# A change to a kernel

A Trainium2 kernel in raw Bass. Each change is traced through the code before it is run; then its result is given, and at the end why.

## The inputs

From the reference program:

~~~python
kernel_name = 'mk_decoder_postln_d1_seqx_r4_5c9d6a'
~~~

The reference program's inputs, by name, type and shape:

~~~text
x: float32 [16, 256, 256]
ctx_1024: float32 [16, 77, 256]
L0_attn_W_qkv: float32 [256, 768]
L0_attn_W_out: float32 [256, 256]
L0_xattn_Wq: float32 [256, 256]
L0_xattn_bq: float32 [256]
L0_xattn_Wk: float32 [256, 256]
L0_xattn_bk: float32 [256]
L0_xattn_Wv: float32 [256, 256]
L0_xattn_bv: float32 [256]
L0_xattn_Wo: float32 [256, 256]
L0_xattn_bo: float32 [256]
L0_ffn_router_w: float32 [256, 14]
L0_ffn_w1: float32 [14, 256, 512]
L0_ffn_b1: float32 [14, 512]
L0_ffn_w2: float32 [14, 512, 256]
L0_ffn_b2: float32 [14, 256]
~~~

## The kernel

This version passes the check below. Parts that the changes do not touch are left out, as marked.

~~~python
from contextlib import ExitStack
import concourse.bass as bass
import numpy as np
from concourse import mybir
P = 128
F32 = mybir.dt.float32
U32 = mybir.dt.uint32
I32 = mybir.dt.int32
ALU = mybir.AluOpType
ACT = mybir.ActivationFunctionType
AX = mybir.AxisListType.X
EPS = 1e-5
class Signal:
    def __init__(self, sem, per, unit=1):
        self.sem, self.per, self.unit = sem, per, unit
    def at(self, b, k=None):
        k = self.per - 1 if k is None else k
        return (b * self.per + (k + 1)) * self.unit
def wait(eng, sig, b, k=None):
    if isinstance(b, int) and b < 0:
        return
    eng.wait_ge(sig.sem, sig.at(b, k))
def decoder_layer(nc, x, ctx_in, w_qkv, w_out, wq, bq, wk, bk, wv, bv, wo, bo, router_w, w1, b1, w2, b2, out):
    B, S, D = x.shape
    K2 = ctx_in.shape[1]
    E, _, F = w1.shape
    H = 16
    DH = D // H
    SEG = 128
    NSEG = S // SEG
    KEYS = SEG // 2
    KC = D // P
    FC = F // P
    HH = H // KC
    NT = B * S // P
    TPB = S // P
    NTILE = NT + E - 1
    SCALE = float(DH) ** -0.5
    CH = -(-HH * K2 // P)
    LASTROWS = HH * K2 - (CH - 1) * P
    G0 = [min(c * P // (2 * K2), HH // 2 - 2) for c in range(CH)]
    assert (KC, NSEG, TPB, HH, DH, SEG // 2 * HH) == (2, 2, 2, 8, 16, 512) and 4 * K2 <= 512
    for g in range(HH // 2):
        lo, hi = 2 * g * K2 // P, (2 * (g + 1) * K2 - 1) // P
        assert hi == lo + 1 and all(0 <= g - G0[c] <= 1 for c in (lo, hi))
    with ExitStack() as top:
        def alloc(stack, name, shape, dt=F32):
            return stack.enter_context(nc.sbuf_tensor(name, shape, dt))
        def psum(name, shape):
            return top.enter_context(nc.psum_tensor(name, shape, F32))
        def signal(name, per, unit=1):
            return Signal(top.enter_context(nc.semaphore(name)), per, unit)
        ps_s = psum("ps_s", [P, 2, 512])
        ps_t = psum("ps_t", [P, 2, 512])
        ps_m = psum("ps_m", [P, 2, 512])
        ps_or = psum("ps_or", [P, 2, 512])
        ps_o, ps_r = ps_or[:, 0, :], ps_or[:, 1, :]
        w1s = alloc(top, "w1s", [P, E, KC, F])
        w2s = alloc(top, "w2s", [P, E, FC, D])
        logits = alloc(top, "logits", [P, NT, E])
        ident = alloc(top, "ident", [P, P])
        ones = alloc(top, "ones", [P, P])
        b1t = alloc(top, "b1t", [P, E * FC])
        eps = alloc(top, "eps", [P, 1])
        neg_half = alloc(top, "neg_half", [P, 1])
        with ExitStack() as part1:
            def sb1(name, shape, dt=F32):
                return alloc(part1, name, shape, dt)
            wqkv_s = sb1("wqkv_s", [P, KC, 3 * D])
            wout_s = sb1("wout_s", [P, KC, D])
            wT = sb1("wT", [P, 4, KC, D])
            router_s = sb1("router_s", [P, KC, E])
            bq_s = sb1("bq_s", [P, KC])
            bk_s = sb1("bk_s", [P, KC])
            bv_s = sb1("bv_s", [P, KC])
            bo_s = sb1("bo_s", [P, D])
            kmask = sb1("kmask", [P, HH])
            vmask = sb1("vmask", [P, CH, 64])
            xs = sb1("xs", [P, TPB, D])
            xres = sb1("xres", [P, TPB, D])
            xT = sb1("xT", [P, KC, S])
            xkT = sb1("xkT", [P, KC, NSEG, 2, KEYS])
            qT = sb1("qT", [P, KC, S])
            kT = sb1("kT", [P, KC, NSEG, KEYS])
            kblk = sb1("kblk", [P, KC, NSEG, HH, KEYS])
            vA = sb1("vA", [P, NSEG, D])
            prob = sb1("prob", [P, 2, 1024])
            probT = sb1("probT", [P, 2, 1024])
            mx = sb1("mx", [P, 2, H])
            den = sb1("den", [P, 2, H])
            rden = sb1("rden", [P, 2, H])
            rden_s = sb1("rden_s", [P, 2, H, DH])
            r_s = sb1("r_s", [P, 2 * P])
# ... lines 94 to 104 left out
            x1r = sb1("x1r", [P, TPB, D])
            x1T = sb1("x1T", [P, KC, S])
            qxT = sb1("qxT", [P, KC, S])
            ctx_s = sb1("ctx_s", [P, D])
# ... lines 109 to 112 left out
            x2s = sb1("x2s", [P, TPB, D])
            x2T = sb1("x2T", [P, KC, S])
        w_raw = [prob, probT]
        NG = NT * E
        XR = 4
        with ExitStack() as part2:
            def sb2(name, shape, dt=F32):
                return alloc(part2, name, shape, dt)
# ... lines 121 to 166 left out
        x2_dram = nc.dram_tensor("x2_rows", (B * S, D), F32, kind="Internal").ap()
# ... lines 168 to 179 left out
        UN = {"a": 2, "x": 4}
# ... lines 181 to 193 left out
        JN = {"xT": 2, "q": 2, "k": 1, "v": 2, "oa": 2, "x1T": 2, "ctxT": 1, "kx": 1, "qx": 2, "vx": 3, "ox": 2,
              "x2T": 2, "rt": 2}
        computed = {j: signal(f"computed_{j}", n) for j, n in JN.items()}
        taken = {j: signal(f"taken_{j}", n) for j, n in JN.items()}
# ... lines 198 to 208 left out
            part1_signals += group.values()
        pool2 = signal("pool2", 1)
        dve2 = signal("dve2", 1)
        exp2_done = signal("exp2_done", 1)
        counts_done = signal("counts_done", 1)
        hot_done = signal("hot_done", 1)
        entry_done = signal("entry_done", 1)
        hot_used = signal("hot_used", 1)
        table_done = signal("table_done", 1)
        table_ready = signal("table_ready", 1)
        f_names = ("idx_g_made", "idx_s_made", "xgT_done", "xgT_copied", "h_done", "h_copied", "hT_done", "gelu_done", "y_done",
                   "bias_added", "res_done", "st3_done", "mv3_done", "ve3_done", "rs3_done", "ln3_done")
        f = {n: signal(n, 1) for n in f_names}
        gathered = [signal(f"gathered{m}", 1, 16) for m in range(XR)]
        b2_loaded = [signal(f"b2_loaded{m}", 1, 16) for m in range(XR)]
        stored = [signal(f"stored{m}", 1, 16) for m in range(XR)]
        def wait_ring(eng, ring, g, m, behind=0):
            wait(eng, ring[(m - behind) % XR], g + (m - behind) // XR)
        def exists(b):
            return not isinstance(b, int) or 0 <= b < B
        JOBS = [
            [("ctxT", 0, 2), ("ox", 0, 3), ("kx", 0, 2), ("x1T", 1, 2)],
            [("qx", 0, 2), ("qx", 1, 2)],
            [("ox", 1, 3), ("vx", 0, 2), ("vx", 1, 2), ("vx", 2, 2)],
            [("oa", 0, 1), ("x2T", 0, 3), ("xT", 0, 0), ("xT", 1, 0), ("rt", 0, 3)],
            [("oa", 1, 1), ("q", 0, 0), ("q", 1, 0), ("k", 0, 0)],
            [("x2T", 1, 3), ("v", 0, 0), ("v", 1, 0), ("x1T", 0, 1), ("rt", 1, 3)],
        ]
        FLAT = [j for step in JOBS for j in step]
        assert len(FLAT) % 2 == 0
        UNITS = [("a", 0), ("a", 1), ("x", 0), ("x", 1), ("x", 2), ("x", 3)]
        LAG = {"a": 1, "x": 2}
        LAST_LAG = 3
        FIRST_FULL = LAST_LAG + 1
        def job_before(n, i):
            for back in range(2, 4 * len(FLAT), 2):
                m, it = (n - back) % len(FLAT), i + (n - back) // len(FLAT)
                if exists(it - FLAT[m][2]):
                    return FLAT[m][0], FLAT[m][1], it - FLAT[m][2]
            return None
        def unit_at(n, i):
            it = i + n // 6
            kind, k = UNITS[n % 6]
            return kind, k, it - LAG[kind], (n % 6) % 2
        def unit_before(n, i, by):
            for back in range(by, 24, by):
                u = unit_at(n - back, i)
                if exists(u[2]):
                    return u[:3]
            return None
        def wait_for(eng, signals, event):
            if event is not None:
                wait(eng, signals[event[0]], event[2], event[1])
        def bank_of(n):
            return ps_m[:, n % 2, 0:256]
        def jobs_of(step, i):
            start = sum(len(s) for s in JOBS[:step])
            for n, (job, k, lag) in enumerate(JOBS[step], start):
                if exists(i - lag):
                    yield n, job, k, i - lag
        block = top.enter_context(nc.Block())
        DVE_LEXP, DVE_ONEHOT, POOL2 = 3, 7, 4
        out_rows = out.rearrange("b s d -> (b s) d")
        def tail_of_part1(eng):
            for sig in part1_signals:
                wait(eng, sig, B - 1)
        N_LOADS = 12
        def for_tiles(eng, one, extra):
            first, last = 2 * XR, (NTILE - 2) // XR * XR
            for j in range(first):
                one(j, j // XR, j % XR)
            with eng.Fori(first // XR, last // XR) as g:
                for m in range(XR):
                    one(g * XR + m, g, m)
            for j in range(last, NTILE + extra):
                one(j, j // XR, j % XR)
        def loop_batches(eng, iteration):
            for i in range(FIRST_FULL):
                iteration(eng, i)
            with eng.Fori(FIRST_FULL, B) as i:
                iteration(eng, i)
            for i in range(B, B + LAST_LAG):
                iteration(eng, i)
        def settled(eng):
            eng.sem_inc(carried.sem, 1)
        def sp_iteration(sp, i):
            p, a, c, z = i, i - 1, i - 2, i - 3
            if exists(a):
                wait(sp, taken["oa"], a - 1, 1)
                sp.dma_start(xres[:], x_tiles(a)).then_inc(xres_loaded.sem, 16)
                wait(sp, computed["ctxT"], a - 1)
                sp.dma_start(ctx_s[0:K2, :], row_of(ctx_in, a)).then_inc(ctx_loaded.sem, 16)
            if exists(z):
                wait(sp, ln_done[2], z, 0)
                sp.dma_start(x2_tile(z, 0), x2s[:, 0, :]).then_inc(x2_stored[0].sem, 16)
                wait(sp, ln_done[2], z, 1)
                sp.dma_start(x2_tile(z, 1), x2s[:, 1, :]).then_inc(x2_stored[1].sem, 16)
            if not isinstance(i, int) or i < B - 1:
                wait(sp, computed["xT"], p)
                sp.dma_start(xs[:], x_tiles(p + 1)).then_inc(x_loaded.sem, 16)
        def row_of(t, b):
            if isinstance(b, int):
                return t[b]
            return t[bass.ds(b, 1)].rearrange("a s d -> (a s) d")
        def x_tiles(b):
            return row_of(x, b).rearrange("(t p) d -> p t d", p=P)
        def x2_tile(b, t):
            v = x2_dram.rearrange("(b t p) d -> b t p d", t=TPB, p=P)
            if isinstance(b, int):
                return v[b, t]
            return v[bass.ds(b, 1), t].rearrange("a p d -> (a p) d")
        def load_experts(sp, e):
            if isinstance(e, int):
                d1, d2, s1, s2 = w1s[:, e], w2s[:, e], w1[e], w2[e]
            else:
                d1 = w1s[:, bass.ds(e, 1)].rearrange("p a c f -> p (a c) f")
                d2 = w2s[:, bass.ds(e, 1)].rearrange("p a c f -> p (a c) f")
                s1 = w1[bass.ds(e, 1)].rearrange("a d f -> (a d) f")
                s2 = w2[bass.ds(e, 1)].rearrange("a d f -> (a d) f")
            sp.dma_start(d1, s1.rearrange("(c p) f -> p c f", p=P)).then_inc(experts_loaded.sem, 16)
            sp.dma_start(d2, s2.rearrange("(c p) d -> p c d", p=P)).then_inc(experts_loaded.sem, 16)
        @block.sync
        def _(sp):
            def load(dst, src):
                sp.dma_start(dst, src).then_inc(w_loaded.sem, 16)
            sp.dma_start(xs[:], x_tiles(0)).then_inc(x_loaded.sem, 16)
            load(wqkv_s[:], w_qkv.rearrange("(c p) n -> p c n", p=P))
            for n, w in enumerate((wq, wk, wv, wo)):
                raw = w_raw[n // 2][:, n % 2, 0:KC * D].rearrange("p (c d) -> p c d", c=KC)
                load(raw, w.rearrange("(c p) d -> p c d", p=P))
            load(wout_s[:], w_out.rearrange("(c p) n -> p c n", p=P))
            load(router_s[:], router_w.rearrange("(c p) n -> p c n", p=P))
            for dst, src in ((bq_s, bq), (bk_s, bk), (bv_s, bv)):
                with nc.allow_non_contiguous_dma("a bias of 256 values, by partition"):
                    load(dst[:], src.rearrange("(c p) -> p c", p=P))
            load(bo_s[:], bo.rearrange("(a d) -> a d", a=1).to_broadcast([P, D]))
            load(oTa[0:E * FC, 0, 0:P], b1.rearrange("e (c p) -> (e c) p", p=P))
            early = E - (B - 1 - FIRST_FULL)
            for i in range(FIRST_FULL):
                sp_iteration(sp, i)
                if i < early:
                    load_experts(sp, i)
            with sp.Fori(FIRST_FULL, B - 1) as i:
                sp_iteration(sp, i)
                load_experts(sp, i - (FIRST_FULL - early))
            for i in range(B - 1, B + LAST_LAG):
                sp_iteration(sp, i)
            sp.wait_ge(table_ready.sem, 2)
            def b2_load(j, g, m):
                e = sp.value_load(e_i[0:1, j:j + 1] if isinstance(j, int) else e_i[0:1, bass.ds(j, 1)],
                                  min_val=0, max_val=E - 1)
                wait(sp, f["bias_added"], j - XR)
                src = b2[bass.ds(e, 1), :].to_broadcast([P, D])
                sp.dma_start(b2r[:, m, :], src).then_inc(b2_loaded[m].sem, 16)
            for_tiles(sp, b2_load, 0)
        def transpose(dst, src):
            return nc.tensor.transpose(dst, src, ident[:])
        def pe_scores(pe, n, i):
            kind, k, b, par = unit_at(n, i)
            if not exists(b):
                return
            wait_for(pe, sub_done, unit_before(n, i, 1))
            if kind == "a":
                wait(pe, taken["q"], b)
                wait(pe, kblk_made, b)
                for h in range(KC):
                    last = nc.tensor.matmul(ps_s[:, h, :], qT[:, h, k * SEG:(k + 1) * SEG],
                                            kblk[:, h, k].rearrange("p h k -> p (h k)"), start=True, stop=True)
            else:
                wait(pe, taken["qx"], b)
                wait(pe, kxblk_made, b)
                t, h = k // 2, k % 2
                for q in range(2):
                    last = nc.tensor.matmul(ps_s[:, q, 0:4 * K2], qxT[:, h, t * P:(t + 1) * P],
                                            kxblk[:, h, 4 * q:4 * q + 4].rearrange("p h k -> p (h k)"),
                                            start=True, stop=True)
            last.then_inc(sc_done[kind].sem, 1)
        def pe_probT(pe, n, i):
            kind, k, b, par = unit_at(n, i)
            if not exists(b):
                return
            wait(pe, exp_done[kind], b, k)
            wait_for(pe, pT_copied, unit_before(n, i, 1))
            width = H * KEYS if kind == "a" else HH * K2
            for c in range(-(-width // P)):
                cols = min(P, width - c * P)
                last = transpose(ps_t[0:cols, c // 4, (c % 4) * P:(c % 4) * P + P],
                                 prob[:, par, c * P:c * P + cols])
            last.then_inc(pT_done[kind].sem, 1)
        def pe_attend(pe, n, i):
            kind, k, b, par = unit_at(n, i)
            if not exists(b):
                return
            wait_for(pe, norm_done, unit_before(n, i, 1))
            wait(pe, spread_done[kind], b, k)
            for h in range(KC if kind == "a" else 1):
                last = transpose(ps_r[:, h * P:(h + 1) * P],
                                 rden_s[:, par, h * HH:(h + 1) * HH].rearrange("p h d -> p (h d)"))
            last.then_inc(r_done[kind].sem, 1)
            wait(pe, pT_copied[kind], b, k)
            if kind == "a":
                wait(pe, taken["v"], b)
                for pair in range(H // 2):
                    g, h = pair % 4, pair // 4
                    last = nc.tensor.matmul(ps_o[32 * g:32 * g + 32, h * P:(h + 1) * P],
                                            vA[:, k, 32 * pair:32 * pair + 32],
                                            probT[:, par, pair * P:(pair + 1) * P], start=True, stop=True)
            else:
                wait(pe, taken["vx"], b)
                h = k % 2
                for part in range(2):
                    for g in range(HH // 2):
                        c = 2 * g * K2 // P + part
                        rows = LASTROWS if c == CH - 1 else P
                        off = 32 * (g - G0[c])
                        last = nc.tensor.matmul(ps_o[32 * g:32 * g + 32, 0:P], vX[0:rows, c, h, off:off + 32],
                                                probT[0:rows, par, c * P:(c + 1) * P],
                                                start=(part == 0), stop=(part == 1))
            last.then_inc(pv_done[kind].sem, 1)
        def pe_job(pe, n, job, k, b, i):
            dst = bank_of(n)
            wait_for(pe, taken, job_before(n, i))
            def project(lhs, rhs, dst=dst, width=D):
                for c in range(KC):
                    last = nc.tensor.matmul(dst[:, 0:width], lhs(c), rhs(c), start=(c == 0), stop=(c == KC - 1))
                return last
            cols = slice(k * P, (k + 1) * P)
            if job == "xT":
                wait(pe, x_loaded, b)
                for c in range(KC):
                    last = transpose(dst[:, c * P:(c + 1) * P], xs[:, k, c * P:(c + 1) * P])
            elif job == "x1T":
                wait(pe, ln_done[1], b, k)
                for c in range(KC):
                    last = transpose(dst[:, c * P:(c + 1) * P], x1[:, k, c * P:(c + 1) * P])
            elif job == "x2T":
                wait(pe, ln_done[2], b, k)
                for c in range(KC):
                    last = transpose(dst[:, c * P:(c + 1) * P], x2s[:, k, c * P:(c + 1) * P])
            elif job == "ctxT":
                wait(pe, ctx_loaded, b)
                for c in range(KC):
                    last = nc.tensor.transpose(dst[:, c * P:c * P + K2], ctx_s[0:K2, c * P:(c + 1) * P],
                                               ident[0:K2, 0:K2])
            elif job == "q":
                wait(pe, taken["xT"], b)
                last = project(lambda c: wqkv_s[:, c, cols], lambda c: xT[:, c, :])
            elif job == "k":
                for h in range(KC):
                    last = project(lambda c: wqkv_s[:, c, D + h * P:D + (h + 1) * P],
                                   lambda c: xkT[:, c, :, 0, :], dst[:, h * P:], P)
            elif job == "v":
                wait(pe, taken["xT"], b)
                last = project(lambda c: xkT[:, c, k].rearrange("p w k -> p (w k)"),
                               lambda c: wqkv_s[:, c, 2 * D:3 * D])
            elif job == "oa":
                wait(pe, norm_done["a"], b, k)
                last = project(lambda c: oTa[:, c, cols], lambda c: wout_s[:, c, :])
            elif job == "qx":
                wait(pe, taken["x1T"], b)
                last = project(lambda c: wT[:, 0, c, cols], lambda c: x1T[:, c, :])
            elif job == "kx":
                wait(pe, taken["ctxT"], b)
                for h in range(KC):
                    last = project(lambda c: wT[:, 1, c, h * P:(h + 1) * P],
                                   lambda c: ctxT3[:, c].rearrange("p r k -> p (r k)")[:, 0:P], dst[:, h * P:], P)
            elif job == "vx":
                wait(pe, taken["ctxT"], b)
                for m, ch in enumerate(range(2 * k, min(2 * k + 2, CH))):
                    off = ch * P % K2
                    last = project(
                        lambda c: ctxT3[:, c].rearrange("p r k -> p (r k)")[:, off:off + P],
                        lambda c: wT[:, 2, c].rearrange("p (h j) -> p h j", h=KC)[:, :, 32 * G0[ch]:32 * G0[ch] + 64],
                        dst[:, m * P:], P)
            elif job == "ox":
                wait(pe, norm_done["x"], b, 2 * k + 1)
                last = project(lambda c: oTx[:, c, cols], lambda c: wT[:, 3, c, :])
            elif job == "rt":
                wait(pe, taken["x2T"], b, k)
                last = project(lambda c: x2T[:, c, cols], lambda c: router_s[:, c, :], dst, E)
            last.then_inc(computed[job].sem, 1)
        def pe_iteration(pe, i):
            for s in range(6):
                pe_scores(pe, s, i)
                pe_probT(pe, s - 1, i)
                pe_attend(pe, s - 2, i)
                for n, job, k, b in jobs_of(s, i):
                    pe_job(pe, n, job, k, b, i)
        @block.tensor
        def _(pe):
            pe.wait_ge(w_loaded.sem, 16 * N_LOADS)
            pe.wait_ge(consts_ready.sem, 1)
            for n in range(4):
                raw = w_raw[n // 2][:, n % 2, 0:KC * D].rearrange("p (c d) -> p c d", c=KC)
                ps = (ps_s, ps_t)[n // 2][:, n % 2, :]
                for c in range(KC):
                    for r in range(KC):
                        last = transpose(ps[:, c * D + r * P:c * D + (r + 1) * P], raw[:, r, c * P:(c + 1) * P])
            nc.tensor.transpose(ps_o[:, 0:E * FC], oTa[0:E * FC, 0, 0:P],
                                ident[0:E * FC, 0:E * FC]).then_inc(wT_ready.sem, 1)
            pe.wait_ge(wT_drained.sem, 1)
            for c in range(KC):
                last = nc.tensor.matmul(ps_m[:, 0, 0:D], bv_s[:, c:c + 1].to_broadcast([P, P]), wT[:, 3, c, :],
                                        start=(c == 0), stop=(c == KC - 1))
            last.then_inc(wT_ready.sem, 1)
            pe.wait_ge(bo_ready.sem, 1)
            loop_batches(pe, pe_iteration)
            pe.wait_ge(pool2.sem, POOL2)
            pe.wait_ge(dve2.sem, DVE_ONEHOT)
            hot = onehot[:].rearrange("p t e -> p (t e)")
            nc.tensor.matmul(ps_s[:, 0, 0:NG], tri[:], hot, start=True, stop=True)
            nc.tensor.matmul(ps_s[:, 1, 0:NG], ones[:], hot, start=True, stop=True).then_inc(counts_done.sem, 1)
            pe.wait_ge(entry_done.sem, 1)
            for t in range(NT):
# ... lines 523 to 528 left out
            def gathered_rows(j, g, m):
                wait_ring(pe, gathered, g, m)
                wait(pe, f["xgT_copied"], j - 2)
                for c in range(KC):
                    last = transpose(ps_or[:, m % 2, c * P:(c + 1) * P], xg[:, m, c * P:(c + 1) * P])
                last.then_inc(f["xgT_done"].sem, 1)
            def expert_of(j):
                return pe.value_load(e_i[0:1, j:j + 1] if isinstance(j, int) else e_i[0:1, bass.ds(j, 1)],
                                     min_val=0, max_val=E - 1)
            def one(j, g, m):
                if not isinstance(j, int) or 1 <= j <= NTILE:
                    wait(pe, f["h_copied"], j - 1)
                    wait(pe, f["gelu_done"], j - 3)
# ... lines 542 to 544 left out
                    last.then_inc(f["hT_done"].sem, 1)
                if not isinstance(j, int) or j < NTILE:
                    e = expert_of(j)
                    wait(pe, f["xgT_copied"], j)
# ... lines 549 to 553 left out
                    last.then_inc(f["h_done"].sem, 1)
                if not isinstance(j, int) or j + 1 < NTILE:
                    gathered_rows(j + 1, g + (m + 1) // XR, (m + 1) % XR)
                if not isinstance(j, int) or 1 <= j <= NTILE:
# ... lines 558 to 566 left out
            for_tiles(pe, one, 1)
        def act_probT(act, n, i):
            kind, k, b, par = unit_at(n, i)
            if not exists(b):
                return
            wait(act, pT_done[kind], b, k)
            wait_for(act, pv_done, unit_before(n, i, 2))
            if kind == "a":
                last = nc.scalar.copy(probT[:, par, :], ps_t[:].rearrange("p b n -> p (b n)"))
            else:
                nc.scalar.copy(probT[:, par, 0:512], ps_t[:, 0, :])
                last = nc.scalar.copy(probT[0:LASTROWS, par, 512:640], ps_t[0:LASTROWS, 1, 0:P])
            last.then_inc(pT_copied[kind].sem, 1)
        def act_spread(act, n, i):
            kind, k, b, par = unit_at(n, i)
            if not exists(b):
                return
            heads = H if kind == "a" else HH
            wait(act, rec_done[kind], b, k)
            wait_for(act, r_done, unit_before(n, i, 2))
            nc.scalar.copy(rden_s[:, par, 0:heads],
                           rden[:, par, 0:heads, None].to_broadcast([P, heads, DH])).then_inc(
                               spread_done[kind].sem, 1)
        def act_rden(act, n, i):
            kind, k, b, par = unit_at(n, i)
            if not exists(b):
                return
            wait(act, r_done[kind], b, k)
            wait_for(act, norm_done, unit_before(n, i, 1))
            width = KC * P if kind == "a" else P
            nc.scalar.copy(r_s[:, 0:width], ps_r[:, 0:width]).then_inc(r_copied[kind].sem, 1)
        def act_exp(act, n, i):
            kind, k, b, par = unit_at(n, i)
            if not exists(b):
                return
            width = H * KEYS if kind == "a" else HH * K2
            wait(act, sub_done[kind], b, k)
            nc.scalar.activation(prob[:, par, 0:width], prob[:, par, 0:width], ACT.Exp,
                                 scale=SCALE).then_inc(exp_done[kind].sem, 1)
        def act_take(act, n, job, k, b):
            src = bank_of(n)
            wait(act, computed[job], b, k)
            pair = src.rearrange("p (c n) -> p c n", c=KC)
            cols = slice(k * P, (k + 1) * P)
            if job == "xT":
                wait(act, computed["q"], b - 1)
                wait(act, computed["v"], b - 1)
                nc.scalar.copy(xT[:, :, cols], pair)
                grid = pair.rearrange("p c (r o k e) -> p c r o k e", o=2, k=8, e=2)
                dst = xkT[:, :, k].rearrange("p c w (r o k) -> p c w r o k", o=2, k=8)
                for o in range(2):
                    for c in range(KC):
                        keys = grid[:, c, None, :, o, :, o].to_broadcast([P, 2, SEG // 32, 8])
                        last = nc.scalar.copy(dst[:, c, :, :, o, :], keys)
            elif job == "q":
                wait(act, sc_done["a"], b - 1)
                last = nc.scalar.copy(qT[:, k, :], src)
            elif job == "k":
                wait(act, kblk_made, b - 1)
                last = nc.scalar.copy(kT[:].rearrange("p c s k -> p (c s k)"), src)
            elif job == "v":
                wait(act, pv_done["a"], b - 1)
                dst = vA[:, k, :].rearrange("p (g o d) -> p g o d", o=2, d=DH)
                s4 = src.rearrange("p (g o d) -> p g o d", o=2, d=DH)
                for o in range(2):
                    rows = slice(o * KEYS, (o + 1) * KEYS)
                    last = nc.scalar.copy(dst[rows, :, o, :], s4[rows, :, o, :])
            elif job == "x1T":
                wait(act, computed["qx"], b - 1)
                last = nc.scalar.copy(x1T[:, :, cols], pair)
            elif job == "ctxT":
                wait(act, computed["kx"], b - 1)
                wait(act, computed["vx"], b - 1)
                for c in range(KC):
                    last = nc.scalar.copy(ctxT3[:, c], pair[:, c, None, 0:K2].to_broadcast([P, 3, K2]))
            elif job == "kx":
                wait(act, kxblk_made, b - 1)
                for c in range(KC):
                    last = nc.scalar.activation(kxT[:, c, :], pair[:, c, 0:K2], ACT.Identity, bias=bk_s[:, c:c + 1])
            elif job == "qx":
                wait(act, sc_done["x"], b - 1)
                last = nc.scalar.activation(qxT[:, k, :], src, ACT.Identity, bias=bq_s[:, k:k + 1])
            elif job == "x2T":
                wait(act, computed["rt"], b - 1, k)
                last = nc.scalar.copy(x2T[:, :, cols], pair)
            elif job == "rt":
                t = b * TPB + k
                dst = logits[:, t, :] if isinstance(t, int) else logits[:, bass.ds(t, 1), :].rearrange("p a e -> p (a e)")
                last = nc.scalar.copy(dst, src[:, 0:E])
            last.then_inc(taken[job].sem, 1)
        BY_DVE = ("oa", "ox", "vx")
        def act_iteration(act, i):
            for s in range(6):
                act_probT(act, s - 1, i)
                act_rden(act, s - 2, i)
                act_spread(act, s - 1, i)
                mine = [j for j in jobs_of(s, i) if j[1] not in BY_DVE]
                for j in mine[:1]:
                    act_take(act, *j)
                act_exp(act, s, i)
                for j in mine[1:]:
                    act_take(act, *j)
        @block.scalar
        def _(act):
            act.wait_ge(wT_ready.sem, 1)
            for n in range(4):
                ps = (ps_s, ps_t)[n // 2][:, n % 2, :]
                nc.scalar.copy(wT[:, n].rearrange("p c d -> p (c d)"), ps)
            nc.scalar.copy(b1t[:], ps_o[:, 0:E * FC]).then_inc(wT_drained.sem, 1)
            act.wait_ge(consts_ready.sem, 1)
            loop_batches(act, act_iteration)
            act.wait_ge(dve2.sem, DVE_LEXP)
            nc.scalar.activation(lexp[:].rearrange("p t e -> p (t e)"), tmp_a[:].rearrange("p t e -> p (t e)"),
                                 ACT.Exp).then_inc(exp2_done.sem, 1)
            act.wait_ge(table_ready.sem, 2)
            def rows_copy(j, m):
                wait(act, f["xgT_done"], j)
                wait(act, f["h_done"], j - 2)
                nc.scalar.copy(xgT[:, m % 2, :], ps_or[:, m % 2, 0:D]).then_inc(f["xgT_copied"].sem, 1)
            def one(j, g, m):
                if not isinstance(j, int) or 1 <= j <= NTILE:
                    e = act.value_load(e_i[0:1, j - 1:j] if isinstance(j, int) else e_i[0:1, bass.ds(j - 1, 1)],
                                       min_val=0, max_val=E - 1)
                    wait(act, f["hT_done"], j - 1)
                    wait(act, f["y_done"], j - 3)
                    for c in range(FC):
                        last = nc.scalar.activation(hT[:, (m - 1) % 2, c, :],
                                                    ps_t[:, (m - 1) % 2, c * P:(c + 1) * P], ACT.Gelu,
                                                    bias=b1t[:, bass.ds(e * FC + c, 1)])
                    last.then_inc(f["gelu_done"].sem, 1)
                if not isinstance(j, int) or j + 1 < NTILE:
                    rows_copy(j + 1, m + 1)
            rows_copy(0, 0)
            for_tiles(act, one, 1)
        def unit_views(kind, par):
            if kind == "a":
                return (ps_s[:].rearrange("p b (h k) -> p (b h) k", k=KEYS),
                        prob[:, par, :].rearrange("p (h k) -> p h k", k=KEYS), H, mx[:, par, :],
                        mx[:, par, :, None].to_broadcast([P, H, KEYS]))
            return (ps_s[:, :, 0:4 * K2].rearrange("p b (h k) -> p b h k", k=K2),
                    prob[:, par, 0:HH * K2].rearrange("p (b h k) -> p b h k", b=2, k=K2), HH,
                    mx[:, par, 0:HH].rearrange("p (b h) -> p b h", b=2),
                    mx[:, par, 0:HH].rearrange("p (b h) -> p b h", b=2)[:, :, :, None].to_broadcast([P, 2, 4, K2]))
        def dve_softmax(dve, n, i):
            kind, k, b, par = unit_at(n, i)
            if not exists(b):
                return
            s, p, _, m, mb = unit_views(kind, par)
            wait(dve, sc_done[kind], b, k)
            nc.vector.tensor_reduce(m, s, axis=AX, op=ALU.max).then_inc(max_done[kind].sem, 1)
            wait(dve, max_done[kind], b, k)
            wait_for(dve, pT_done, unit_before(n, i, 2))
            nc.vector.tensor_tensor(p, s, mb, ALU.subtract).then_inc(sub_done[kind].sem, 1)
        def dve_denominator(dve, n, i):
            kind, k, b, par = unit_at(n, i)
            if not exists(b):
                return
            heads, width = (H, KEYS) if kind == "a" else (HH, K2)
            wait(dve, exp_done[kind], b, k)
            nc.vector.tensor_reduce(den[:, par, 0:heads],
                                    prob[:, par, 0:heads * width].rearrange("p (h k) -> p h k", k=width),
                                    axis=AX, op=ALU.add).then_inc(sum_done[kind].sem, 1)
            wait(dve, sum_done[kind], b, k)
            wait_for(dve, spread_done, unit_before(n, i, 2))
            nc.vector.reciprocal(rden[:, par, 0:heads], den[:, par, 0:heads]).then_inc(rec_done[kind].sem, 1)
        def dve_normalise(dve, n, i):
            kind, k, b, par = unit_at(n, i)
            if not exists(b):
                return
            wait(dve, pv_done[kind], b, k)
            wait(dve, r_copied[kind], b, k)
            if kind == "a":
                wait(dve, computed["oa"], b - 1, k)
                last = nc.vector.tensor_tensor(oTa[:, :, k * SEG:(k + 1) * SEG],
                                               ps_o[:, 0:256].rearrange("p (c n) -> p c n", c=KC),
                                               r_s[:].rearrange("p (c n) -> p c n", c=KC), ALU.mult)
            else:
                t, h = k // 2, k % 2
                wait(dve, computed["ox"], b - 1, t)
                last = nc.vector.tensor_tensor(oTx[:, h, t * P:(t + 1) * P], ps_o[:, 0:P], r_s[:, 0:P], ALU.mult)
            last.then_inc(norm_done[kind].sem, 1)
        def dve_take(dve, n, job, k, b):
            src = bank_of(n)
            wait(dve, computed[job], b, k)
            if job == "vx":
                wait(dve, pv_done["x"], b - 1)
                chunks = slice(2 * k, min(2 * k + 2, CH))
                m = chunks.stop - chunks.start
                nc.vector.tensor_tensor(vX[:, chunks], src[:, 0:m * P].rearrange("p (c h j) -> p c h j", c=m, h=KC),
                                        vmask[:, chunks, None, :].to_broadcast([P, m, KC, 64]),
                                        ALU.mult).then_inc(taken[job].sem, 1)
                return
            which = 1 if job == "oa" else 2
            s = sums(which, k)
            q = 2 * (which - 1) + k
            if job == "oa":
                wait(dve, xres_loaded, b)
                add = xres[:, k, :]
            else:
                wait(dve, x1r_made, b)
                add = x1r[:, k, :]
            nc.vector.tensor_tensor(s[:], src, add, ALU.add).then_inc(taken[job].sem, 1)
            wait(dve, taken[job], b, k)
            nc.vector.bn_stats(st[:, q, :], s[:]).then_inc(stats_done[which].sem, 1)
            wait(dve, stats_done[which], b, k)
            wait(dve, eps_added[which], b - 1, k)
            settled(dve)
            nc.vector.bn_aggr(mv[:, q, :], st[:, q, :]).then_inc(mean_done[which].sem, 1)
        def sums(which, k):
            return ((sum1, sum1b), (sum2, sum2b))[which - 1][k]
        def dve_layernorm(dve, which, k, b):
            if not exists(b):
                return
            q = 2 * (which - 1) + k
            wait(dve, rstd_done[which], b, k)
            if which == 1:
                wait(dve, computed["x1T"], b - 1, 1)
                wait(dve, x1r_made, b - 1)
                dst = x1
            else:
                wait(dve, computed["x2T"], b - 1, k)
                wait(dve, x2_stored[k], b - 1)
                dst = x2s
            nc.vector.tensor_scalar(dst[:, k, :], sums(which, k)[:], mv[:, q, 0:1], rstd[:, q:q + 1],
                                    ALU.subtract, ALU.mult).then_inc(ln_done[which].sem, 1)
        def dve_iteration(dve, i):
            for s in range(6):
                dve_denominator(dve, s - 1, i)
                dve_softmax(dve, s, i)
                if s in (4, 5):
                    dve_layernorm(dve, 1, s - 4, i - 1)
                if s in (1, 3):
                    dve_layernorm(dve, 2, s // 2, i - 3)
                dve_normalise(dve, s - 2, i)
                for n, job, k, b in jobs_of(s, i):
                    if job in BY_DVE:
                        dve_take(dve, n, job, k, b)
        @block.vector
        def _(dve):
            nc.vector.memset(vA[:].rearrange("p s d -> p (s d)"), 0.0)
            nc.vector.memset(eps[:], EPS)
            nc.vector.memset(neg_half[:], -0.5).then_inc(dve2.sem, 1)
            dve.wait_ge(wT_ready.sem, 2)
            dve.wait_ge(w_loaded.sem, 16 * N_LOADS)
            nc.vector.tensor_tensor(bo_s[:], ps_m[:, 0, 0:D], bo_s[:], ALU.add).then_inc(bo_ready.sem, 1)
            dve.wait_ge(consts_ready.sem, 1)
            loop_batches(dve, dve_iteration)
            chain = [1]
            def link(ins):
                chain[0] += 1
                ins.then_inc(dve2.sem, 1)
                dve.wait_ge(dve2.sem, chain[0])
                return chain[0]
            flat = lambda t: t[:].rearrange("p a b -> p (a b)")
            tail_of_part1(dve)
            dve.wait_ge(pool2.sem, POOL2)
            link(nc.vector.tensor_reduce(lmax[:], logits[:], axis=AX, op=ALU.max))
            n = link(nc.vector.tensor_tensor(tmp_a[:], logits[:], lmax[:, :, None].to_broadcast([P, NT, E]),
                                             ALU.subtract))
            assert n == DVE_LEXP
            link(nc.vector.tensor_tensor(onehot[:], logits[:], lmax[:, :, None].to_broadcast([P, NT, E]),
                                         ALU.is_equal))
# ... lines 829 to 909 left out
            for_tiles(dve, one, 3)
        def pool_rstd(pool, which, k, b):
            if not exists(b):
                return
            q = 2 * (which - 1) + k
            wait(pool, mean_done[which], b, k)
            wait(pool, ln_done[which], b - 1, k)
            nc.gpsimd.tensor_tensor(ve[:, q:q + 1], mv[:, q, 1:2], eps[:], ALU.add).then_inc(eps_added[which].sem, 1)
            wait(pool, eps_added[which], b, k)
            nc.gpsimd.tensor_tensor(rstd[:, q:q + 1], ve[:, q:q + 1], neg_half[:], ALU.pow).then_inc(
                rstd_done[which].sem, 1)
        def pool_iteration(pool, i):
            p, a, c, z = i, i - 1, i - 2, i - 3
            pool_rstd(pool, 2, 0, z)
            if exists(c):
                wait(pool, taken["kx"], c)
                wait(pool, sc_done["x"], c - 1)
                for h in range(KC):
# ... lines 928 to 931 left out
            if exists(c):
                wait(pool, ln_done[1], c)
                wait(pool, taken["ox"], c - 1)
                nc.gpsimd.tensor_tensor(x1r[:], x1[:], bo_s[:, None, :].to_broadcast([P, TPB, D]),
                                        ALU.add).then_inc(x1r_made.sem, 1)
# ... lines 937 to 949 left out
            def link(ins):
                made[0] += 1
                ins.then_inc(consts_made.sem, 1)
                pool.wait_ge(consts_made.sem, made[0])
# ... lines 954 to 992 left out
            def column(c, j):
                return table[:, c, j:j + 1] if isinstance(j, int) else table[:, c, bass.ds(j, 1)]
            def gather(j, g, m):
                wait(pool, f["res_done"], j - XR)
                wait(pool, f["xgT_done"], j - XR)
                wait_ring(pool, gathered, g, m, XR)
                nc.gpsimd.tensor_copy(idx_g[:, m:m + 1], column(0, j)).then_inc(f["idx_g_made"].sem, 1)
                wait(pool, f["idx_g_made"], j)
                settled(pool)
                nc.gpsimd.indirect_dma_start(xg[:, m, :], None, x2_dram,
                                             bass.IndirectOffsetOnAxis(ap=idx_g[:, m:m + 1], axis=0),
                                             bounds_check=B * S - 1, oob_is_err=False).then_inc(gathered[m].sem, 16)
# ... lines 1005 to 1030 left out
_INS = ["x", "ctx_1024", "L0_attn_W_qkv", "L0_attn_W_out", "L0_xattn_Wq", "L0_xattn_bq", "L0_xattn_Wk",
        "L0_xattn_bk", "L0_xattn_Wv", "L0_xattn_bv", "L0_xattn_Wo", "L0_xattn_bo", "L0_ffn_router_w", "L0_ffn_w1",
        "L0_ffn_b1", "L0_ffn_w2", "L0_ffn_b2"]
def kernel(**inputs):
# ... lines 1035 to 1038 left out
    for name in _INS:
        a = np.ascontiguousarray(inputs[name])
        arrays[f"in_{name}"] = a
        args.append(nc.dram_tensor(f"in_{name}", a.shape, mybir.dt.from_np(a.dtype), kind="ExternalInput").ap())
    shape = inputs["x"].shape
    args.append(nc.dram_tensor("out", shape, mybir.dt.float32, kind="ExternalOutput").ap())
# ... lines 1045 to 1048 left out
~~~

## The check

Each version is built for the chip and then run in the instruction-level simulator with its race detector on. The run must end, and the outputs must be finite and agree with the reference within bounds. A version can fail by a data race, a semaphore race, a deadlock, NaN or inf, wrong values, a read of memory that it has not written, or a refusal by the build. The simulator fills memory that was never written with NaN and refuses most reads of bytes that still belong to an earlier tile.

## Change 1, to the kernel above

~~~diff
--- before.py
+++ after.py
@@ -69,7 +69,7 @@
             wqkv_s = sb1("wqkv_s", [P, KC, 3 * D])
             wout_s = sb1("wout_s", [P, KC, D])
             wT = sb1("wT", [P, 4, KC, D])
-            router_s = sb1("router_s", [P, KC, E])
+            router_s = sb1("router_s", [P, KC, 64])
             bq_s = sb1("bq_s", [P, KC])
             bk_s = sb1("bk_s", [P, KC])
             bv_s = sb1("bv_s", [P, KC])
@@ -227,13 +227,17 @@
         def exists(b):
             return not isinstance(b, int) or 0 <= b < B
         JOBS = [
-            [("ctxT", 0, 2), ("ox", 0, 3), ("kx", 0, 2), ("x1T", 1, 2)],
-            [("qx", 0, 2), ("qx", 1, 2)],
-            [("ox", 1, 3), ("vx", 0, 2), ("vx", 1, 2), ("vx", 2, 2)],
-            [("oa", 0, 1), ("x2T", 0, 3), ("xT", 0, 0), ("xT", 1, 0), ("rt", 0, 3)],
-            [("oa", 1, 1), ("q", 0, 0), ("q", 1, 0), ("k", 0, 0)],
-            [("x2T", 1, 3), ("v", 0, 0), ("v", 1, 0), ("x1T", 0, 1), ("rt", 1, 3)],
+            [("ctxT", 0, 2), ("ox", 0, 3), ("x1T", 1, 2), ("kx", 0, 2)],
+            [("qx", 0, 2), ("qx", 1, 2), ("x2T", 0, 3)],
+            [("vx", 0, 2), ("ox", 1, 3), ("vx", 1, 2), ("vx", 2, 2)],
+            [("xT", 0, 0), ("oa", 0, 1), ("xT", 1, 0), ("rt", 0, 3)],
+            [("q", 0, 0), ("oa", 1, 1), ("k", 0, 0), ("q", 1, 0)],
+            [("v", 0, 0), ("x2T", 1, 3), ("v", 1, 0), ("x1T", 0, 1), ("rt", 1, 3)],
         ]
+        PE_ORDER = ("scores", "job", "probT", "job", "attend")
+        ACT_ORDER = ("job", "probT", "spread", "rden", "exp")
+        DVE_ORDER = ("softmax", "denominator", "layernorm", "normalise")
+        LN_STEPS = {4: (1, 0), 5: (1, 1), 1: (2, 0), 3: (2, 1)}
         FLAT = [j for step in JOBS for j in step]
         assert len(FLAT) % 2 == 0
         UNITS = [("a", 0), ("a", 1), ("x", 0), ("x", 1), ("x", 2), ("x", 3)]
@@ -337,7 +341,7 @@
                 raw = w_raw[n // 2][:, n % 2, 0:KC * D].rearrange("p (c d) -> p c d", c=KC)
                 load(raw, w.rearrange("(c p) d -> p c d", p=P))
             load(wout_s[:], w_out.rearrange("(c p) n -> p c n", p=P))
-            load(router_s[:], router_w.rearrange("(c p) n -> p c n", p=P))
+            load(router_s[:, :, 0:E], router_w.rearrange("(c p) n -> p c n", p=P))
             for dst, src in ((bq_s, bq), (bk_s, bk), (bv_s, bv)):
                 with nc.allow_non_contiguous_dma("a bias of 256 values, by partition"):
                     load(dst[:], src.rearrange("(c p) -> p c", p=P))
@@ -485,15 +489,22 @@
                 last = project(lambda c: oTx[:, c, cols], lambda c: wT[:, 3, c, :])
             elif job == "rt":
                 wait(pe, taken["x2T"], b, k)
-                last = project(lambda c: x2T[:, c, cols], lambda c: router_s[:, c, :], dst, E)
+                last = project(lambda c: x2T[:, c, cols], lambda c: router_s[:, c, :], dst, 64)
             last.then_inc(computed[job].sem, 1)
         def pe_iteration(pe, i):
             for s in range(6):
-                pe_scores(pe, s, i)
-                pe_probT(pe, s - 1, i)
-                pe_attend(pe, s - 2, i)
-                for n, job, k, b in jobs_of(s, i):
-                    pe_job(pe, n, job, k, b, i)
+                jobs = list(jobs_of(s, i))
+                for what in PE_ORDER:
+                    if what == "scores":
+                        pe_scores(pe, s, i)
+                    elif what == "probT":
+                        pe_probT(pe, s - 1, i)
+                    elif what == "attend":
+                        pe_attend(pe, s - 2, i)
+                    elif what == "job" and jobs:
+                        pe_job(pe, *jobs.pop(0), i)
+                for job in jobs:
+                    pe_job(pe, *job, i)
         @block.tensor
         def _(pe):
             pe.wait_ge(w_loaded.sem, 16 * N_LOADS)
@@ -657,15 +668,20 @@
         BY_DVE = ("oa", "ox", "vx")
         def act_iteration(act, i):
             for s in range(6):
-                act_probT(act, s - 1, i)
-                act_rden(act, s - 2, i)
-                act_spread(act, s - 1, i)
                 mine = [j for j in jobs_of(s, i) if j[1] not in BY_DVE]
-                for j in mine[:1]:
-                    act_take(act, *j)
-                act_exp(act, s, i)
-                for j in mine[1:]:
-                    act_take(act, *j)
+                for what in ACT_ORDER:
+                    if what == "probT":
+                        act_probT(act, s - 1, i)
+                    elif what == "rden":
+                        act_rden(act, s - 2, i)
+                    elif what == "spread":
+                        act_spread(act, s - 1, i)
+                    elif what == "exp":
+                        act_exp(act, s, i)
+                    elif what == "job" and mine:
+                        act_take(act, *mine.pop(0))
+                for job in mine:
+                    act_take(act, *job)
         @block.scalar
         def _(act):
             act.wait_ge(wT_ready.sem, 1)
@@ -791,19 +807,25 @@
                                     ALU.subtract, ALU.mult).then_inc(ln_done[which].sem, 1)
         def dve_iteration(dve, i):
             for s in range(6):
-                dve_denominator(dve, s - 1, i)
-                dve_softmax(dve, s, i)
-                if s in (4, 5):
-                    dve_layernorm(dve, 1, s - 4, i - 1)
-                if s in (1, 3):
-                    dve_layernorm(dve, 2, s // 2, i - 3)
-                dve_normalise(dve, s - 2, i)
-                for n, job, k, b in jobs_of(s, i):
-                    if job in BY_DVE:
-                        dve_take(dve, n, job, k, b)
+                mine = [j for j in jobs_of(s, i) if j[1] in BY_DVE]
+                for what in DVE_ORDER:
+                    if what == "denominator":
+                        dve_denominator(dve, s - 1, i)
+                    elif what == "softmax":
+                        dve_softmax(dve, s, i)
+                    elif what == "layernorm" and s in LN_STEPS:
+                        which, k = LN_STEPS[s]
+                        dve_layernorm(dve, which, k, i - (1 if which == 1 else 3))
+                    elif what == "normalise":
+                        dve_normalise(dve, s - 2, i)
+                    elif what == "job" and mine:
+                        dve_take(dve, *mine.pop(0))
+                for job in mine:
+                    dve_take(dve, *job)
         @block.vector
         def _(dve):
             nc.vector.memset(vA[:].rearrange("p s d -> p (s d)"), 0.0)
+            nc.vector.memset(router_s[:, :, E:], 0.0)
             nc.vector.memset(eps[:], EPS)
             nc.vector.memset(neg_half[:], -0.5).then_inc(dve2.sem, 1)
             dve.wait_ge(wT_ready.sem, 2)
~~~

### Trace

1. The hunks, in order.
 - `router_s` grows from `[P, KC, E]` to `[P, KC, 64]`.
 - `JOBS` is reordered, `("x2T", 0, 3)` moves from step 3 to step 1, and `PE_ORDER`, `ACT_ORDER`, `DVE_ORDER` and `LN_STEPS` are new. This changes the job numbers n, and so the `ps_m` banks n % 2.
 - The router DMA writes `router_s[:, :, 0:E]`.
 - The "rt" matmul writes 64 columns of its bank.
 - `pe_iteration` interleaves up to two jobs with scores, probT and attend.
 - `act_iteration` runs one job first, then probT, spread, rden, exp, then the rest.
 - `dve_iteration` runs softmax, denominator, layernorm, normalise, then all its jobs.
 - The Vector engine gains a memset of `router_s[:, :, E:]`.

2. Router bytes. The DMA fills columns 0..E-1 and the memset fills E..63, so they are disjoint and together cover both chunks. Does the PE read the memset half too early? The PE passes `pe.wait_ge(bo_ready.sem, 1)` before `loop_batches`, and `bo_ready` is incremented by a Vector instruction issued after the memset. The Trainium skill, VectorE page, says that the next operation does not start until the pipe empties but warns that this is no visibility fence. Here the increment of `bo_ready` sits on the bo add, a Vector compute instruction that stands behind the router, eps and neg_half memsets in the same in-order queue, so the PE's wait on it covers the memset; the first "rt" comes only in iteration 3. The output is 64 fp32 values of a 256-wide half bank, and `act_take` reads `src[:, 0:E]`. The load count is still 1+4+1+1+3+1+1 = 12 = `N_LOADS`. Growth is below 512 bytes per partition, so no space sum is taken.

3. Job numbers after the change: 0 ctxT, 1 ox0, 2 x1T1, 3 kx; 4 qx0, 5 qx1, 6 x2T0; 7 vx0, 8 ox1, 9 vx1, 10 vx2; 11 xT0, 12 oa0, 13 xT1, 14 rt0; 15 q0, 16 oa1, 17 k, 18 q1; 19 v0, 20 x2T1, 21 v1, 22 x1T0, 23 rt1. That is 24 jobs, so `assert len(FLAT) % 2 == 0` holds. Within each job name k still rises, x1T0 (lag 1) preceding x1T1 (lag 2) of the same batch, so the counts in `computed` and `taken` keep their meaning.

4. Job "k" has no wait for `taken["xT"]` of its own. Can it read `xkT` early? q0 (15) precedes k (17) on the PE and executes `wait(pe, taken["xT"], b)`. Overwriting `xkT` waits for `computed["v"]` of b - 1, and v comes after k on the PE. No gap appears.

5. Vector reordering. softmax(s) now precedes denominator(s-1). It writes `prob[:, par]` of s, while the denominator reads the other parity. denominator(s-2) ran one step earlier, followed by `wait(dve, sum_done[kind], b, k)`. The `mx` row of unit s-2 is free, because `sc_done` of s follows the PE's wait on `sub_done` of s-1.

6. Steady trip, all jobs present, step 2. PE: scores(2), vx0, probT(1), ox1, attend(0), vx1, vx2. DVE: softmax(2), denominator(1), normalise(0), vx0, ox1, vx1, vx2. vx1 (n=9) waits for vx0 (n=7) taken. The DVE takes vx0 after normalise(0), which needs attend(0), and attend(0) is ahead of vx1 on the PE. ox1 (n=8) waits for x2T0 (n=6), taken by ACT in step 1. The order runs through.

7. Steady step 1: x2T0 is the third PE job, after attend(-1). It needs `ln_done[2]` k=0, made in DVE step 1 from rstd, whose mean comes from ox0 in DVE step 0. `pool_rstd(pool, 2, 0, z)` is the first Pool item shown in an iteration. Steps 3 to 5 behave alike: rt0 (14) waits for oa0 (12) with attend(1) between them on the PE, and q1 (18) waits for oa1 (16) with attend(2) between. Part of `pool_iteration` is left out, and its middle is not judged.

8. ACT, first job before probT: its PE counterpart is issued right after scores(s), which needs `sub_done` of s-1 from the previous DVE step. rden(s-2) waits for attend(s-2), behind at most two PE jobs. In a full iteration those two wait only on jobs of earlier steps, so this closes for full iterations.

9. Fill trips, where jobs drop out. `jobs_of` yields a job only `if exists(i - lag)`, and `pe_iteration` does `jobs.pop(0)` from the filtered list. Which job then lands in the second slot, before attend?
 - i=0 step 3: xT0, xT1. xT1 (13) waits for xT0 (11), which ACT takes first. Fine.
 - i=0 step 5: v0, v1. v1 waits for v0, again ACT's first item. Fine.
 - i=1 step 5: v0, v1 before attend(3). Unit x1 has b = -1, and ACT takes v0 first. Fine.
 - i=2 step 0: ctxT, x1T1. x1T1 (2) waits for ctxT (0), ACT's first item. Fine.

10. i=2 step 2: ox1 has lag 3, so 2 - 3 = -1 and it is dropped. The list is vx0, vx1, vx2, each for b=0. The PE stream becomes scores(2), vx0, probT(1), vx1, attend(0), vx2. For vx1, `wait_for(pe, taken, job_before(n, i))` with n=9 and back=2 gives m=7, it=2: ("vx", 0, 0) exists. The wait is `taken["vx"]` >= (0*3+1)*1 = 1.

11. Who raises `taken["vx"]` to 1? Only `dve_take` for vx0, since "vx" is in `BY_DVE`. `DVE_ORDER` holds no "job", so the take sits in the trailing `for job in mine`, after `dve_normalise(dve, 0, 2)`. `unit_at(0, 2)` is ("a", 0, b=1, par 0). Batch 1 exists, since the loops from `FIRST_FULL` = 4 up to B - 1 need a larger B. That normalise executes `wait(dve, pv_done["a"], 1, 0)`, that is, >= (1*2+1) = 3.

12. Is the third increment of `pv_done["a"]` ahead of the blocked wait? Unit a0 of batch 0 (i=1 step 2) gives 1 and a1 of batch 0 (i=1 step 3) gives 2. The third is `pe_attend(pe, 0, 2)`, issued after vx1 in the PE's stream. The PE stands at vx1 waiting for the DVE's take of vx0, and the DVE stands at normalise waiting for that attend. The r_copied wait depends on the same attend through `r_done`. No other engine increments either semaphore. These are Python-unrolled trips, so the cycle is on every schedule.

13. Could something stop the run earlier? Steps 2 to 9 show no race, unwritten read or illegal operand in iterations 0 and 1. The old order placed `pe_attend` before every job, so this cycle arises from the new interleave together with the missing ox1.

14. Forecast: the first fault is a certain circular wait between the PE and the Vector engine in iteration 2, step 2, over `taken["vx"]` >= 1 and `pv_done["a"]` >= 3. The router padding and the Vector reordering are expected to be harmless.

Verdict before the run: it deadlocks (chance of passing: 3 in 100).

### Result

The version deadlocked.

~~~text
DeadlockException: Deadlock detected!
simulate(): machine quiescent with 5 timeline(s) still parked — deadlock:
  Core 0: PE waits for DVE, DVE waits for PE.
  The program has branches, so an instruction said to be still to come may never run.
  Core 0: PE is stuck at I-691 (EventSemaphore, just before kernel.py:437): taken_vx (Sem161) is 0 and must be >= 1. DVE I-4822 (TensorTensor, kernel.py:771) would add 1, but comes 2 instructions after I-4819, where DVE is stuck; 14 more instructions would add to it.
  Core 0: DVE is stuck at I-4819 (EventSemaphore, just before kernel.py:756): pv_done_a (Sem121) is 2 and must be >= 3. PE I-709 (Matmult, kernel.py:417) would add 1, but comes 16 instructions after I-691, where PE is stuck; 7 more instructions would add to it.
  Core 0: SP is stuck at I-80 (DMACopy, kernel.py:312): computed_xT (Sem139) is 4 and must be >= 6. PE I-722 (Matmult, kernel.py:369) would add 1, but comes 25 instructions after I-691, where PE is stuck; 5 more instructions would add to it.
  Core 0: PL is stuck at I-6104 (EventSemaphore, just before kernel.py:939): mean_done1 (Sem170) is 2 and must be >= 3. DVE I-4849 (BNStatsAggregate, kernel.py:790) would add 1, but comes 17 instructions after I-4819, where DVE is stuck; 7 more instructions would add to it.
  Core 0: ACT is stuck at I-3365 (EventSemaphore, just before kernel.py:608): r_done_a (Sem119) is 2 and must be >= 3. PE I-699 (Matmult, kernel.py:369) would add 1, but comes 7 instructions after I-691, where PE is stuck; 7 more instructions would add to it.
~~~

## Trying a fix

Steps 10 to 12 found it: `taken_vx` 0 against 1 holds PE, `pv_done_a` 2 against 3 holds DVE. Compacted job lists lose their slots; ACT's does too, when `rt0` comes first at i=B. A missing job must leave its slot empty on both engines.

~~~diff
--- before.py
+++ after.py
@@ -495,4 +495,5 @@
             for s in range(6):
                 jobs = list(jobs_of(s, i))
+                slot = sum(len(step) for step in JOBS[:s])
                 for what in PE_ORDER:
                     if what == "scores":
@@ -502,6 +503,8 @@
                     elif what == "attend":
                         pe_attend(pe, s - 2, i)
-                    elif what == "job" and jobs:
-                        pe_job(pe, *jobs.pop(0), i)
+                    elif what == "job":
+                        if jobs and jobs[0][0] == slot:
+                            pe_job(pe, *jobs.pop(0), i)
+                        slot += 1
                 for job in jobs:
                     pe_job(pe, *job, i)
@@ -670,4 +673,5 @@
             for s in range(6):
                 mine = [j for j in jobs_of(s, i) if j[1] not in BY_DVE]
+                first = sum(len(step) for step in JOBS[:s])
                 for what in ACT_ORDER:
                     if what == "probT":
@@ -679,5 +683,5 @@
                     elif what == "exp":
                         act_exp(act, s, i)
-                    elif what == "job" and mine:
+                    elif what == "job" and mine and mine[0][0] == first:
                         act_take(act, *mine.pop(0))
                 for job in mine:
~~~

In iteration 2, step 2, `vx1` now follows `attend(0)`. At i=B, step 3, `rt0` follows `attend(1)` on PE, and ACT runs `rden(1)` before taking it. Jobs ahead of `attend` then need only banks freed in earlier steps. Full trips, semaphore counts and memory sizes stay unchanged. The left-out middle of `pool_iteration` and a race in code never reached remain risks, but the printed waits close in fill, steady and drain trips. Chance of passing: 88 in 100.

The patched version passed the check.

The run confirms that the slot rule, applied to the job lists of PE and ACT, ends the circular wait between PE and DVE in the simulator; the patched version was not run on a chip. It cures the fault. Full trips keep the new order; in partial trips a job whose own place is behind `attend`, such as `vx1`, stays behind it. No run tested the ACT hunk alone. "Must" is too strong: a "job" entry before "normalise" in `DVE_ORDER` is another likely place.

## Why change 1 failed

Each queue's waits stand in program order, so a job may stand ahead of "attend" only if nothing that it waits for depends on that same attend. This rule comes from the code. Before the change, `pe_iteration` placed `pe_attend` ahead of every job, and `act_iteration` placed `act_rden` ahead of every take, so dropping a job could not break it.

A chip would hang too, since the Trainium skill's page on debugging hangs names an unsatisfiable set of semaphore waits as a cause. The chip case was not run.

The trace in hindsight. The verdict was right, and steps 10 to 12 decided it; their recount holds. Step 7 left the middle of `pool_iteration` unjudged, and the verdict did not rest on it. The message shows Pool parked on `mean_done1`, downstream of DVE. Step 9 covered fill trips only, while the drain has the same slip at i=B, step 3. The patched version keeps the 64-column router padding, the order tables and the Vector reordering, and it passed, which fits the trace's view of the padding and the reordering as harmless.

To carry over. When jobs are interleaved with pipeline stages by slot, trace the fill and drain iterations in which some jobs are absent: a filtered list can move a later job ahead of the stage that its bank predecessor's release depends on. Follow each moved job's wait to the engine that performs that release and to what that engine waits for first.
